# A change to a kernel

A Trainium2 kernel in raw Bass. Each change is traced through the code before it is run; then its result is given, and at the end why.

## The inputs

From the reference program:

~~~python
kernel_name = 'mk_cond_resid_d2_seqx_r4_4d42ba'
~~~

The reference program's inputs, by name, type and shape:

~~~text
x: float32 [32, 256, 256]
cond_1024: float32 [32, 256]
L0_cond_base_up: float32 [256, 256]
L0_cond_base_down: float32 [256, 256]
L0_cond_ln_gamma: float32 [256]
L0_cond_ln_beta: float32 [256]
L0_cond_W1: float32 [256, 256]
L0_cond_bias1: float32 [256]
L0_cond_W2: float32 [256, 8192]
L0_cond_bias2: float32 [8192]
L1_cond_W: float32 [256, 512]
L1_cond_b: float32 [256]
L1_cond_alpha: float32 [256]
~~~

## The kernel

This version passes the check below.

~~~python
from contextlib import ExitStack
import concourse.bass as bass
from concourse import mybir
F32 = mybir.dt.float32
BF16 = mybir.dt.bfloat16
F16 = mybir.dt.float16
F32R = mybir.dt.float32r
ACT = mybir.ActivationFunctionType
ALU = mybir.AluOpType
AX = mybir.AxisListType
P = 128
EPS = 1e-5
GATE_BESIDE = {9: ((0, 1, "lh0"),), 10: ((0, 1, "lh1"),), 11: ((1, 1, "lh0"),), 12: ((1, 1, "lh1"),),
               13: ((0, 1, "hl0"),), 14: ((0, 1, "hl1"), (1, 1, "hl"), (0, 0, "hh")),
               15: ((0, 0, "lh"), (0, 0, "hl"), (1, 0, "hh"), (1, 0, "lh"), (1, 0, "hl"))}
GATE_ALONE = {9: ((0, 1, "lh"), (1, 1, "lh")), 10: ((0, 1, "hl"),), 11: ((1, 1, "hl"), (0, 0, "hh")),
              12: ((1, 0, "hh"), (0, 0, "lh")), 13: ((1, 0, "lh"), (0, 0, "hl")), 14: ((1, 0, "hl"),)}
WARM_UP = 20
VARIANCE = 6
def build(nc, x, cond, base_up, base_down, gamma, beta, W1, bias1, W2, bias2, W, b, alpha, out):
    B, T, D = x.shape
    C = D // P
    R = W2.shape[1] // (4 * D)
    TB = 512 // B
    NBLK = T // TB
    TOK = B * TB
    BG = P // R
    G = B // BG
    HALF = TOK // 2
    TILE_B = P // TB
    TILES = TOK // P
    assert C == 2 and G == 2 and TILES == 4 and NBLK % 2 == 0 and NBLK >= 6
    with ExitStack() as ctx:
        def sb(name, shape, dt=F32):
            return ctx.enter_context(nc.sbuf_tensor(name, shape, dt))
        def bank(name):
            return ctx.enter_context(nc.psum_tensor(name, [P, 512], F32))
        def sem(name):
            return ctx.enter_context(nc.semaphore(name))
        pre_gate = [[bank(f"pre_gate{p}{m}") for m in range(C)] for p in range(2)]
        mlp = [bank(f"mlp{m}") for m in range(C)]
        spare = bank("spare")
        turn = bank("turn")
        ident = sb("ident", [P, P])
        mask = sb("mask", [P, TILE_B, TB])
        w_nat = sb("w_nat", [P, C, 2 * D])
        wT = sb("wT", [P, 2 * C, D])
        wh_rest = sb("wh_rest", [P, C, D])
        wh_part = sb("wh_part", [P, 3, C, D], BF16)
        down = sb("down", [P, C, D])
        up_nat = sb("up_nat", [P, C, D])
        upT = sb("upT", [P, C, D])
        down_hi, down_lo = (sb(f"down_{w}", [P, C, D], F32R) for w in ("hi", "lo"))
        up_hi, up_lo = (sb(f"up_{w}", [P, C, D], F32R) for w in ("hi", "lo"))
        wz_hi, wz_lo = (sb(f"wz_{w}", [P, C, D], F32R) for w in ("hi", "lo"))
        ones_bf = sb("ones_bf", [P, TOK], BF16)
        b_rows = sb("b_rows", [P, D])
        b_rest = sb("b_rest", [P, D])
        b_hi = sb("b_hi", [P, D], BF16)
        b_mid = sb("b_mid", [P, D], BF16)
        b_part = sb("b_part", [P, D], BF16)
        w1 = sb("w1", [P, C, D])
        w2 = sb("w2", [P, 2, 2, C, 4, P * R // 2])
        biasT = sb("biasT", [P, 4, C, R])
        w_all = sb("w_all", [P, 2, P * R])
        adapt = sb("adapt", [P, 4, C, B, R])
        a1T = sb("a1T", [P, G, D])
        b2T = sb("b2T", [P, G, D])
        cond_sb = sb("cond_sb", [B, D])
        cond_sq = sb("cond_sq", [B, D])
        cond_n = sb("cond_n", [B, D])
        stat = sb("stat", [B, 8])
        cols = sb("cols", [P, 4, C])
        leak_col = sb("leak_col", [P, C])
        condT = sb("condT", [P, C, B])
        cT = sb("cT", [P, C, B])
        hidT0 = sb("hidT0", [P, C, B])
        x_nat = sb("x_nat", [P, 2, TILES, D])
        xT = sb("xT", [P, 2, C, TOK])
        u_sb = sb("u_sb", [P, G, 2, P])
        v_sb = sb("v_sb", [P, G, 2, P])
        x_hi, x_lo = (sb(f"x_{w}", [P, C, TOK], F32R) for w in ("hi", "lo"))
        hid = sb("hid", [P, C, TOK])
        hid_hi, hid_lo = (sb(f"hid_{w}", [P, C, TOK], F32R) for w in ("hi", "lo"))
        z_hi, z_lo = (sb(f"z_{w}", [P, C, TB, B], F32R) for w in ("hi", "lo"))
        zp = sb("zp", [P, 2, C, TB, B, 2])
        h_all = sb("h_all", [P, 2, C, TB, B])
        yT = w2[:, 0, 0, 0, :, :].rearrange("p g n -> p (g n)").rearrange("p (a c t) -> p a c t", a=2, c=C)
        y_nat = w2[:, 0, 0, 1, :, :].rearrange("p g n -> p (g n)").rearrange("p (a q d) -> p a q d", a=2, q=TILES)
        gl = sb("gl", [P, C, B, 2])
        pre = [sb("pre0", [P, B, 2]), spare[:, 0:2 * B].rearrange("p (b j) -> p b j", j=2)]
        h_hi = sb("h_hi", [P, C, B], F16)
        h_lo = sb("h_lo", [P, C, B], F16)
        s_small, s_b, s_w, s_base, s_w1, s_bias2, s_x0 = (sem(n) for n in (
            "small_landed", "b_landed", "w_landed", "base_landed", "w1_landed", "bias2_landed", "cond_landed"))
        s_w2 = [[sem(f"w2_landed{j}{k}") for k in range(C)] for j in range(4)]
        s_zero = sem("zeroed")
        s_parts = sem("weight_parts_ready")
        s_ident, s_mask = sem("ident_ready"), sem("mask_ready")
        s_dve, s_act = sem("dve_chain"), sem("act_chain")
        s_prep_pe, s_prep_ev = sem("prep_matmul"), sem("prep_evacuated")
        s_wgen, s_wcopy = sem("adapters_made"), sem("adapters_copied")
        s_wturn, s_adapt = sem("adapters_turned"), sem("adapters_ready")
        s_rows_ps, s_rows = sem("adapter_rows_turned"), sem("adapter_rows_ready")
        s_pairs = sem("pairs_cleared")
        s_normed, s_cond = sem("conditioning_normed"), sem("conditioning_ready")
        s_hid0 = sem("adapter_hidden_ready")
        x_landed = [sem(f"x_landed{p}") for p in range(2)]
        y_stored = [sem(f"y_stored{p}") for p in range(2)]
        x_turned, x_copied = sem("x_turned"), sem("x_copied")
        y_turned, y_copied = sem("y_turned"), sem("y_copied")
        u_made, u_masked = sem("u_made"), sem("u_masked")
        v_made, v_masked = sem("v_made"), sem("v_masked")
        mid_made, hid_made = sem("mid_made"), sem("hid_made")
        mlp_made, z_made = sem("mlp_made"), sem("z_made")
        y_made = sem("y_made")
        x_hi_made, x_lo_made = sem("x_hi_made"), sem("x_lo_made")
        hid_hi_made, hid_lo_made = sem("hid_hi_made"), sem("hid_lo_made")
        z_hi_made, z_lo_made = sem("z_hi_made"), sem("z_lo_made")
        gate_in, gate_out = sem("gate_in"), sem("gate_out")
        pre_made = sem("pre_made")
        hi_made, h_made, lo_made = sem("hi_made"), sem("h_made"), sem("lo_made")
        leaked = sem("leaked")
        def wait(eng, s, value):
            if not isinstance(value, int) or value > 0:
                eng.wait_ge(s, value)
        def landed(n, p):
            return 8 * TILES * (n - p) + 16 * TILES
        def each_block(eng, body, peeled=2):
            for n in (0, 1):
                body(n, n, 0, n + 2 < NBLK, True, n >= 1)
            with eng.Fori(1, (NBLK - peeled) // 2) as i:
                for p in range(2):
                    body(2 * i + p, p, i, True, True, True)
            for n in range(NBLK - peeled, NBLK):
                body(n, n % 2, n // 2, n + 2 < NBLK, n + 1 < NBLK, True)
        block = ctx.enter_context(nc.Block())
        @block.sync
        def _(sp):
            def load_x(n, p):
                for q in range(TILES):
                    sp.dma_start(x_nat[:, p, q, :],
                                  x[q * TILE_B:(q + 1) * TILE_B, bass.ds(n * TB, TB), :]
                                  ).then_inc(x_landed[p], 16)
            def store_y(n, p, half):
                for q in (2 * half, 2 * half + 1):
                    sp.dma_start(out[q * TILE_B:(q + 1) * TILE_B, bass.ds(n * TB, TB), :],
                                 y_nat[:, p, q, :]).then_inc(y_stored[p], 16)
            def load_w2(stage, piece):
                view = W2.rearrange("(k p) (t g j n) -> k t j p g n", p=P, t=2, g=4, j=2)
                for k in range(C):
                    sp.dma_start(w2[:, stage, piece, k, :, :], view[k, 1 - stage, piece]
                                 ).then_inc(s_w2[2 * stage + piece][k], 16)
            sp.dma_start(cond_sb[:, :], cond).then_inc(s_x0, 16)
            load_x(0, 0)
            for i, v in enumerate((gamma, beta, bias1, alpha)):
                sp.dma_start(cols[:, i, :], v.rearrange("(c p) -> p c", p=P),
                             allow_slow_non_contiguous=True).then_inc(s_small, 16)
            load_x(1, 1)
            load_w2(0, 0)
            load_w2(0, 1)
            load_w2(1, 0)
            load_w2(1, 1)
            def body(n, p, i, front, mid, back):
                if not isinstance(n, int) or n + 3 < NBLK:
                    sp.wait_ge(x_turned, 2 * (n + 2))
                    load_x(n + 3, 1 - p)
                if back:
                    for half in range(2):
                        wait(sp, y_copied, 4 * (n - 1) + 2 * half + 2)
                        store_y(n - 1, 1 - p, half)
            sp.wait_ge(x_turned, 2)
            load_x(2, 0)
            each_block(sp, body, peeled=4)
            for half in range(2):
                sp.wait_ge(y_copied, 4 * (NBLK - 1) + 2 * half + 2)
                store_y(NBLK - 1, (NBLK - 1) % 2, half)
            for p in range(2):
                sp.wait_ge(y_stored[p], 16 * TILES * NBLK // 2)
        @block.gpsimd
        def _(pool):
            pool.memset(ident[:, :], 0.0).then_inc(s_ident, 1)
            pool.wait_ge(s_ident, 1)
            pool.affine_select(out=ident[:, :], in_=ident[:, :], compare_op=ALU.not_equal, fill=1.0,
                               base=0, pattern=[[-1, P]], channel_multiplier=1).then_inc(s_ident, 1)
            pool.dma_start(w_nat[:, :, :], W.rearrange("(c p) n -> p c n", p=P)).then_inc(s_w, 16)
            pool.dma_start(up_nat[:, :, :], base_up.rearrange("(c p) n -> p c n", p=P)).then_inc(s_base, 16)
            pool.dma_start(down[:, :, :], base_down.rearrange("(c p) n -> p c n", p=P)).then_inc(s_base, 16)
            pool.dma_start(w1[:, :, :], W1.rearrange("(c p) n -> p c n", p=P)).then_inc(s_w1, 16)
            pool.memset(mask[:, :, :], 1.0).then_inc(s_mask, 1)
            pool.wait_ge(s_mask, 1)
            for rows in (slice(0, P // 2), slice(P // 2, P)):
                pool.affine_select(out=mask[rows], in_=mask[rows], compare_op=ALU.is_ge, fill=0.0,
                                   base=0, pattern=[[-R, TILE_B], [0, TB]], channel_multiplier=1).then_inc(s_mask, 1)
            pool.wait_ge(s_mask, 3)
            for rows in (slice(0, P // 2), slice(P // 2, P)):
                pool.affine_select(out=mask[rows], in_=mask[rows], compare_op=ALU.is_ge, fill=0.0,
                                   base=R - 1, pattern=[[R, TILE_B], [0, TB]], channel_multiplier=-1).then_inc(s_mask, 1)
            pool.wait_ge(s_mask, 5)
            pool.memset(zp[:, :, :, :, :, 0].rearrange("p a c s b -> p (a c s b)"), 0.0).then_inc(s_pairs, 1)
        @block.tensor
        def _(pe):
            def turn_x(n, p, half):
                if half == 0:
                    pe.wait_ge(x_landed[p], landed(n, p))
                    wait(pe, x_copied, 4 * n)
                    wait(pe, x_hi_made, 4 * (n - 2))
                    wait(pe, y_copied, 4 * (n - 3))
                else:
                    pe.wait_ge(x_copied, 4 * n + 2)
                    wait(pe, x_hi_made, 4 * (n - 2) + 2 if not isinstance(n, int) or n >= 2 else 0)
                for c in range(C):
                    for q in range(2):
                        mm = pe.transpose(turn[:, (2 * c + q) * P:(2 * c + q + 1) * P],
                                          x_nat[:, p, 2 * half + q, c * P:(c + 1) * P], ident[:, :])
                mm.then_inc(x_turned, 1)
            def turn_y(n, p, half):
                pe.wait_ge(y_made, 4 * n + 2 * half + 2)
                if half == 0:
                    pe.wait_ge(x_copied, 4 * min(n + 4, NBLK) if isinstance(n, int) else 4 * (n + 4))
                    pe.wait_ge(x_hi_made, 4 * min(n + 2, NBLK - 2) if isinstance(n, int) else 4 * (n + 2))
                else:
                    pe.wait_ge(y_copied, 4 * n + 2)
                for q in range(2):
                    for c in range(C):
                        t0 = (2 * half + q) * P
                        mm = pe.transpose(turn[:, (2 * q + c) * P:(2 * q + c + 1) * P],
                                          yT[:, p, c, t0:t0 + P], ident[:, :])
                mm.then_inc(y_turned, 1)
            def project(q, src, g, made, bnk):
                for k in range(C):
                    for j in range(2):
                        t0, b0 = (2 * g + j) * P, (2 * g + j) * TILE_B
                        mm = pe.matmul(bnk[j * P // 2:(j + 1) * P // 2, g * P:(g + 1) * P],
                                       adapt[:, q, k, b0:b0 + TILE_B, :]
                                       .rearrange("p b r -> p (b r)"),
                                       src[:, k, t0:t0 + P], start=(k == 0), stop=(k == C - 1))
                if g == G - 1:
                    mm.then_inc(made, 1)
            def project_x(n, p, g, bnk=mlp[1]):
                if g == 0:
                    pe.wait_ge(x_copied, 4 * (n + 1))
                    if bnk is not spare:
                        pe.wait_ge(z_made, 4 * (n - 1) + 2)
                project(2, xT[:, p, :, :], g, u_made, bnk)
            def project_hid(n, g, bnk=mlp[0]):
                if g == 0:
                    pe.wait_ge(hid_made, 4 * (n + 1))
                    wait(pe, hid_hi_made, 4 * (n - 1) + 2 if bnk is not spare else 0)
                project(1, hid[:, :, :], g, v_made, bnk)
            def product(out_cols, weights, src, m, k, start=False, stop=False):
                return pe.matmul(out_cols, weights[:, k, m * P:(m + 1) * P], src, start=start, stop=stop,
                                 skip_group_check=True)
            def down_base_f32(p, m, k, bank):
                product(bank[:, :], down, xT[:, p, k, :], m, k, start=(k == 0))
            def up_base_f32(m, k):
                product(mlp[m][:, :], upT, hid[:, k, :], m, k, start=(k == 0))
            def parts_product(bank, w_hi, w_lo, src_hi, src_lo, m, k, part, opens):
                half = slice(0, TOK) if len(part) == 2 else slice(int(part[2]) * HALF, (int(part[2]) + 1) * HALF)
                product(bank[:, half], w_lo if part[:2] == "lh" else w_hi,
                        (src_lo if part[:2] == "hl" else src_hi)[:, half], m, k,
                        start=(opens and k == 0 and part in ("hh", "hh0")))
            def down_base(n, m, k, parts):
                for part in parts:
                    if part == "hh":
                        pe.wait_ge(x_hi_made, 4 * (n - 1))
                        if k == 0 and m == 0:
                            pe.wait_ge(z_made, 4 * n)
                        if k == 0 and m == 1:
                            pe.wait_ge(u_masked, 4 * (n + 1))
                    if part[:2] == "hl":
                        pe.wait_ge(x_lo_made, 4 * (n - 1))
                    parts_product(mlp[m], down_hi, down_lo, x_hi[:, k, :], x_lo[:, k, :], m, k, part, True)
            def up_base(n, m, k, parts):
                for part in parts:
                    if part == "hh" and k == 0:
                        pe.wait_ge(hid_hi_made, 4 * n)
                        if m == 0:
                            pe.wait_ge(v_masked, 4 * (n + 1))
                    if part[:2] == "hl":
                        pe.wait_ge(hid_lo_made, 4 * (n - 1) + 2 * (k + 1))
                    parts_product(mlp[m], up_hi, up_lo, hid_hi[:, k, :], hid_lo[:, k, :], m, k, part, True)
            def down_adapter(n, m, groups=(0, 1), banks=mlp):
                pe.wait_ge(u_masked, 4 * (n + 1))
                for g in groups:
                    mm = pe.matmul(banks[m][:, g * HALF:(g + 1) * HALF], b2T[:, g, m * P:(m + 1) * P],
                                   u_sb[:, g, :, :].rearrange("p j t -> p (j t)"), start=False, stop=(g == G - 1), skip_group_check=True)
                if G - 1 in groups:
                    mm.then_inc(mid_made, 1)
            def up_adapter(n, m, groups=(0, 1)):
                pe.wait_ge(v_masked, 4 * (n + 1))
                for g in groups:
                    mm = pe.matmul(mlp[m][:, g * HALF:(g + 1) * HALF], a1T[:, g, m * P:(m + 1) * P],
                                   v_sb[:, g, :, :].rearrange("p j t -> p (j t)"), start=False, stop=(g == G - 1), skip_group_check=True)
                if G - 1 in groups:
                    mm.then_inc(mlp_made, 1)
            def gate_bias(n, p, m):
                wait(pe, gate_out, 2 * TB * (n - 1))
                pe.matmul(pre_gate[p][m][:, :], b_part[:, m * P:(m + 1) * P], ones_bf[:, :],
                          start=True, stop=False, skip_group_check=True)
            def gate_z_f32(m, k, half, stop=False):
                pe.wait_ge(z_made, 4 - 2 * k)
                steps = slice(half * TB // 2, (half + 1) * TB // 2)
                return product(pre_gate[0][m][:, half * HALF:(half + 1) * HALF], wT[:, C:2 * C, :],
                               zp[:, 0, k, steps, :, 1].rearrange("p s b -> p (s b)"), m, k, stop=stop)
            def gate_z(n, p, m, k, parts):
                for part in parts:
                    if part[:2] == "hl":
                        pe.wait_ge(z_lo_made, 4 * n - 2 * k)
                    else:
                        pe.wait_ge(z_hi_made, 4 * n - 2 * k)
                    parts_product(pre_gate[p][m], wz_hi, wz_lo,
                                  z_hi[:, k, :, :].rearrange("p s b -> p (s b)"),
                                  z_lo[:, k, :, :].rearrange("p s b -> p (s b)"), m, k, part, False)
            def side_work(s, n, p, front, mid, back):
                q = 1 - p
                if front and s == 0:
                    turn_x(n + 2, p, 0)
                if front and s == 3:
                    turn_x(n + 2, p, 1)
                if mid and s == 0:
                    project_hid(n + 1, 0)
                if mid and s == 1:
                    project_hid(n + 1, 1)
                    up_base(n + 1, 1, 0, ("hh", "lh"))
                if mid and s == 2:
                    up_base(n + 1, 1, 0, ("hl",))
                    up_base(n + 1, 1, 1, ("hh", "lh", "hl0"))
                    gate_bias(n + 1, q, 0)
                if mid and s == 3:
                    up_base(n + 1, 1, 1, ("hl1",))
                    up_base(n + 1, 0, 0, ("hh", "lh"))
                if mid and s == 4:
                    up_adapter(n + 1, 1)
                    up_base(n + 1, 0, 0, ("hl0",))
                if mid and s == 5:
                    up_base(n + 1, 0, 0, ("hl1",))
                    up_base(n + 1, 0, 1, ("hh", "lh", "hl"))
                    gate_bias(n + 1, q, 1)
                if mid and s == 6:
                    up_adapter(n + 1, 0)
                if front and s == 7:
                    project_x(n + 2, p, 0)
                if back and s == 7:
                    turn_y(n - 1, q, 0)
                if front and s == 8:
                    project_x(n + 2, p, 1)
                if mid and s == 8:
                    gate_z(n + 1, q, 0, 1, ("hh",))
                    gate_z(n + 1, q, 1, 1, ("hh",))
                if front and s == 9:
                    down_base(n + 2, 0, 0, ("hh", "lh", "hl"))
                    down_base(n + 2, 0, 1, ("hh",))
                if front and s == 10:
                    down_base(n + 2, 0, 1, ("lh", "hl"))
                if back and s == 10:
                    turn_y(n - 1, q, 1)
                if front and s == 11:
                    down_base(n + 2, 1, 0, ("hh", "lh", "hl"))
                    down_base(n + 2, 1, 1, ("hh",))
                if front and s == 12:
                    down_adapter(n + 2, 0)
                if front and s == 13:
                    down_base(n + 2, 1, 1, ("lh", "hl"))
                    down_adapter(n + 2, 1, (0,))
                if front and s == 14:
                    down_adapter(n + 2, 1, (1,))
                if mid:
                    for m, k, part in (GATE_BESIDE if front else GATE_ALONE).get(s, ()):
                        gate_z(n + 1, q, m, k, (part,))
                if not back and s in (0, 1, 2, 3):
                    pe.wait_ge(gate_out, 2 * s + s % 2 + 1)
                    gate_z_f32(s % 2, s // 2, 1)
            def step(n, p, s):
                if not (isinstance(n, int) and n == 0 and s == 0):
                    done = 2 * (TB * n + s) - 2
                    for k in range(C):
                        pe.wait_ge(hi_made, done + k + 1)
                        for m in range(C):
                            for w in range(3):
                                pe.matmul(pre_gate[p][m][:, s * B:(s + 1) * B],
                                          wh_part[:, w, k, m * P:(m + 1) * P], h_hi[:, k, :],
                                          start=False, stop=False, skip_group_check=True)
                    for k in range(C):
                        pe.wait_ge(lo_made, done + k + 1)
                        for m in range(C):
                            for w in range(2):
                                mm = pe.matmul(pre_gate[p][m][:, s * B:(s + 1) * B],
                                               wh_part[:, w, k, m * P:(m + 1) * P], h_lo[:, k, :],
                                               start=False, stop=(k == C - 1 and w == 1),
                                               skip_group_check=True)
                            if k == C - 1:
                                mm.then_inc(gate_in, 1)
            def turned(dst, src, n_in=P):
                pe.transpose(dst, src, ident[0:n_in, 0:n_in]).then_inc(s_prep_pe, 1)
            pe.wait_ge(s_ident, 2)
            for _ in range(WARM_UP):
                pe.transpose(mlp[0][:, 0:P], ident[:, :], ident[:, :])
            pe.wait_ge(s_w, 16)
            for i in range(2 * C):
                for j in range(C):
                    c0 = ((i % 2) * C + j) * P
                    mm = pe.transpose(pre_gate[0][i // 2][:, c0:c0 + P],
                                      w_nat[:, j, i * P:(i + 1) * P], ident[:, :])
                if i % 2:
                    mm.then_inc(s_prep_pe, 1)
            pe.wait_ge(s_base, 32)
            for i in range(C):
                for j in range(C):
                    mm = pe.transpose(spare[:, (i * C + j) * P:(i * C + j + 1) * P],
                                      up_nat[:, j, i * P:(i + 1) * P], ident[:, :])
            mm.then_inc(s_prep_pe, 1)
            turn_x(0, 0, 0)
            pe.wait_ge(s_normed, 1)
            for c in range(C):
                turned(pre_gate[1][0][:, c * B:(c + 1) * B], cond_sb[:, c * P:(c + 1) * P], B)
            for c in range(C):
                turned(pre_gate[1][0][:, (C + c) * B:(C + c + 1) * B],
                       cond_n[:, c * P:(c + 1) * P], B)
            turn_x(0, 0, 1)
            pe.wait_ge(s_w1, 16)
            pe.wait_ge(s_cond, 1)
            for m in range(C):
                for k in range(C):
                    mm = pe.matmul(pre_gate[1][1][:, m * B:(m + 1) * B], w1[:, k, m * P:(m + 1) * P],
                                   cT[:, k, :], start=(k == 0), stop=(k == C - 1))
            mm.then_inc(s_prep_pe, 1)
            def make_adapters(stage, piece):
                for k in range(C):
                    pe.wait_ge(s_w2[2 * stage + piece][k], 16)
                    for g in range(4):
                        mm = pe.matmul(pre_gate[0][piece][g * B:(g + 1) * B, :], hidT0[:, k, :],
                                       w2[:, stage, piece, k, g, :],
                                       start=(k == 0), stop=(k == C - 1), tile_position=(0, g * B))
                mm.then_inc(s_wgen, 1)
            def turn_adapters(stage, banks):
                pe.wait_ge(s_wcopy, 2 * (stage + 1))
                if stage == 1:
                    pe.wait_ge(u_masked, 8)
                wv = w_all[:, stage, :].rearrange("p (d r) -> p d r", r=R)
                for rh in range(2):
                    for r in range(4):
                        mm = pe.transpose(banks[rh][:, r * P:(r + 1) * P], wv[:, :, 4 * rh + r], ident[:, :])
                    mm.then_inc(s_wturn, 1)
            def turn_rows(stage, q, bnk):
                pe.wait_ge(s_adapt, 2 * (stage + 1))
                for g in range(G):
                    for c in range(C):
                        c0 = (g * C + c) * P
                        mm = pe.transpose(bnk[:, c0:c0 + P],
                                          adapt[:, q, c, g * BG:(g + 1) * BG, :].rearrange("p b r -> p (b r)"),
                                          ident[:, :])
                mm.then_inc(s_rows_ps, 1)
            pe.wait_ge(x_copied, 4)
            for m in range(C):
                for k in range(C):
                    down_base_f32(0, m, k, mlp[m])
            pe.wait_ge(s_prep_ev, 3)
            pe.wait_ge(s_hid0, 1)
            turn_x(1, 1, 0)
            make_adapters(0, 0)
            turn_x(1, 1, 1)
            pe.wait_ge(x_copied, 8)
            for k in range(C):
                down_base_f32(1, 0, k, pre_gate[1][0])
            make_adapters(0, 1)
            down_base_f32(1, 1, 0, pre_gate[1][1])
            turn_adapters(0, (turn, spare))
            down_base_f32(1, 1, 1, pre_gate[1][1])
            turn_rows(0, 3, pre_gate[0][0])
            for g in range(G):
                project_x(0, 0, g, spare)
            pe.wait_ge(s_rows, 1)
            for m in range(C):
                down_adapter(0, m)
            for g in range(G):
                project_x(1, 1, g, spare)
            make_adapters(1, 0)
            make_adapters(1, 1)
            pe.wait_ge(hid_made, 4)
            for k in range(C):
                up_base_f32(0, k)
            turn_adapters(1, (turn, spare))
            for k in range(C):
                up_base_f32(1, k)
            pe.wait_ge(s_adapt, 4)
            for g in range(G):
                project_hid(0, g, spare)
            turn_rows(1, 0, pre_gate[0][1])
            for m in range(C):
                down_adapter(1, m, banks=pre_gate[1])
            pe.wait_ge(s_rows, 2)
            for m in (1, 0):
                up_adapter(0, m)
            for m in range(C):
                gate_bias(0, 0, m)
            for m in range(C):
                for k in range(C):
                    pe.matmul(pre_gate[0][m][:, 0:B], wT[:, k, m * P:(m + 1) * P], condT[:, k, :],
                              start=False, stop=False, skip_group_check=True)
            for k in (1, 0):
                for m in range(C):
                    mm = gate_z_f32(m, k, 0, stop=(k == 0))
                    if k == 0:
                        mm.then_inc(gate_in, 1)
            def body(n, p, i, front, mid, back):
                for s in range(TB):
                    step(n, p, s)
                    side_work(s, n, p, front, mid, back)
            pe.wait_ge(s_parts, 3)
            each_block(nc.tensor, body)
            turn_y(NBLK - 1, (NBLK - 1) % 2, 0)
            turn_y(NBLK - 1, (NBLK - 1) % 2, 1)
        @block.scalar
        def _(act):
            def copy_x(n, p, half, c):
                if c == 0:
                    act.wait_ge(x_turned, 2 * n + half + 1)
                    wait(act, z_made, 4 * (n - 1))
                act.activation(xT[:, p, c, half * HALF:(half + 1) * HALF],
                               turn[:, c * HALF:(c + 1) * HALF], ACT.Copy).then_inc(x_copied, 1)
            def copy_x_hi(n, half, c):
                if half == 0 and c == 0:
                    wait(act, mid_made, 2 * n if not isinstance(n, int) or n > 2 else 0)
                act.activation(x_hi[:, c, half * HALF:(half + 1) * HALF],
                               turn[:, c * HALF:(c + 1) * HALF], ACT.Copy).then_inc(x_hi_made, 1)
            def gelu_hi_piece(n, m, half, banks=mlp):
                c0 = half * HALF
                act.activation(hid_hi[:, m, c0:c0 + HALF], banks[m][:, c0:c0 + HALF],
                               ACT.Gelu).then_inc(hid_hi_made, 1)
            def z_hi_piece(n, p, m, g):
                act.wait_ge(z_made, 4 * n + 2 * (1 - m) + g + 1)
                bs = slice(g * BG, (g + 1) * BG)
                act.activation(z_hi[:, m, :, bs], zp[:, p, m, :, bs, 1], ACT.Copy).then_inc(z_hi_made, 1)
            def copy_y(n, p, half, q):
                if q == 0:
                    act.wait_ge(y_turned, 2 * n + half + 1)
                    if half == 0:
                        wait(act, y_stored[p], 8 * TILES * (n - p))
                act.activation(y_nat[:, p, 2 * half + q, :], turn[:, q * D:(q + 1) * D],
                               ACT.Copy).then_inc(y_copied, 1)
            def gelu_piece(n, m, half, banks=mlp):
                if half == 0:
                    act.wait_ge(mid_made, 2 * n + m + 1)
                c0 = half * HALF
                act.activation(hid[:, m, c0:c0 + HALF], banks[m][:, c0:c0 + HALF],
                               ACT.Gelu).then_inc(hid_made, 1)
            def step(n, p, s):
                t2 = 2 * (TB * n + s)
                for c in range(C):
                    act.wait_ge(gate_in, t2 + c + 1)
                    act.activation(gl[:, c, :, 0], pre_gate[p][c][:, s * B:(s + 1) * B],
                                   ACT.Tanh, scale=0.5).then_inc(gate_out, 1)
                for c in range(C):
                    act.wait_ge(pre_made, t2 + c + 1)
                    act.activation(h_hi[:, c, :], pre[c][:, :, 1], ACT.Tanh).then_inc(hi_made, 1)
                    act.activation(h_all[:, p, c, s, :], pre[c][:, :, 1], ACT.Tanh).then_inc(h_made, 1)
            def side_work(s, n, p, front, mid, back):
                q = 1 - p
                for i in range(2):
                    if mid and back and s == 0:
                        gelu_hi_piece(n + 1, 1, i)
                    if front and s in (1, 4):
                        copy_x(n + 2, p, s // 4, i)
                    if front and s in (2, 5):
                        copy_x_hi(n + 2, s // 5, i)
                    if mid and s in (7, 9):
                        z_hi_piece(n + 1, q, 1 - s // 9, i)
                    if back and s in (8, 11):
                        copy_y(n - 1, q, s // 11, i)
                    if front and s in (13, 15):
                        gelu_piece(n + 2, s // 15, i)
                    if front and s == 14:
                        gelu_hi_piece(n + 2, 0, i)
            act.wait_ge(s_zero, 1)
            for i in range(3):
                nc.scalar.dma_start(b_rows[32 * i:32 * i + 1, :],
                                    b.rearrange("(a d) -> a d", a=1)).then_inc(s_b, 16)
            nc.scalar.dma_start(biasT[:, :, :, :], bias2.rearrange("(q c p r) -> p q c r", q=4, c=C, p=P)
                                ).then_inc(s_bias2, 16)
            act.wait_ge(s_dve, VARIANCE)
            act.activation(stat[:, 3:4], stat[:, 2:3], ACT.Sqrt).then_inc(s_act, 1)
            for c in range(C):
                copy_x(0, 0, 0, c)
            for c in range(C):
                copy_x(0, 0, 1, c)
            act.wait_ge(s_prep_pe, 8)
            act.wait_ge(s_small, 16 * 4)
            for m in range(C):
                last = act.activation(hidT0[:, m, :], pre_gate[1][1][:, m * B:(m + 1) * B], ACT.Gelu,
                                      bias=cols[:, 2, m:m + 1])
            last.then_inc(s_hid0, 1)
            def copy_adapters(stage):
                act.wait_ge(s_wgen, 2 * stage + 1)
                act.activation(w_all[:, stage, 0:512], pre_gate[0][0][:, :], ACT.Copy).then_inc(s_wcopy, 1)
            for c in range(C):
                copy_x(1, 1, 0, c)
            copy_adapters(0)
            for c in range(C):
                copy_x(1, 1, 1, c)
            for m in range(C):
                for half in range(2):
                    gelu_piece(0, m, half)
            copy_adapters(1)
            act.wait_ge(s_rows_ps, 2)
            act.activation(a1T[:, :, :].rearrange("p g n -> p (g n)"), pre_gate[0][1][:, :],
                           ACT.Copy).then_inc(s_rows, 1)
            act.wait_ge(v_made, 1)
            act.wait_ge(mid_made, 4)
            for m in range(C):
                for half in range(2):
                    gelu_piece(1, m, half, pre_gate[1])
                    gelu_hi_piece(1, m, half, pre_gate[1])
            def body(n, p, i, front, mid, back):
                wait(act, y_made, 4 * (n - 1))
                for s in range(TB):
                    step(n, p, s)
                    side_work(s, n, p, front, mid, back)
            each_block(nc.scalar, body)
            for half in range(2):
                for q in range(2):
                    copy_y(NBLK - 1, (NBLK - 1) % 2, half, q)
        @block.vector
        def _(dve):
            def mask_piece(n, made, masked, dst, bnk, g, j):
                if g == 0 and j == 0:
                    dve.wait_ge(made, n + 1)
                rows = slice(j * P // 2, (j + 1) * P // 2)
                dve.tensor_tensor(dst[rows, g, j, :], bnk[rows, g * P:(g + 1) * P],
                                  mask[rows, :, :].rearrange("p b s -> p (b s)"), ALU.mult).then_inc(masked, 1)
            def y_piece(n, p, g, c):
                if g == 0 and c == 0:
                    dve.wait_ge(h_made, 2 * TB * (n + 1))
                    wait(dve, y_turned, 2 * (n - 1))
                bs = slice(g * BG, (g + 1) * BG)
                dve.scalar_tensor_tensor(
                    yT[:, p, c, g * HALF:(g + 1) * HALF].rearrange("p (b s) -> p b s", b=BG),
                    zp[:, p, c, :, bs, 1].rearrange("p s b -> p b s"), 2.0,
                    h_all[:, p, c, :, bs].rearrange("p s b -> p b s"), ALU.mult, ALU.add).then_inc(y_made, 1)
            def z_piece(n, p, m, g):
                if g == 0:
                    dve.wait_ge(mlp_made, 2 * n + 2 - m)
                    if m == 1:
                        wait(dve, y_made, 4 * (n - 1))
                c0 = g * HALF
                dve.scalar_tensor_tensor(
                    zp[:, p, m, :, g * BG:(g + 1) * BG, 1].rearrange("p s b -> p b s"),
                    mlp[m][:, c0:c0 + HALF].rearrange("p (b s) -> p b s", b=BG), 0.5,
                    xT[:, p, m, c0:c0 + HALF].rearrange("p (b s) -> p b s", b=BG),
                    ALU.mult, ALU.add).then_inc(z_made, 1)
            def lo_part(dst, full, hi, made):
                dve.tensor_tensor(dst, full, hi.bitcast(F32), ALU.subtract).then_inc(made, 1)
            def x_lo_piece(n, p, half, c):
                dve.wait_ge(x_hi_made, 4 * (n - 2) + 2 * half + c + 1)
                cols_ = slice(half * HALF, (half + 1) * HALF)
                lo_part(x_lo[:, c, cols_], xT[:, p, c, cols_], x_hi[:, c, cols_], x_lo_made)
            def hid_lo_piece(n, m, half):
                dve.wait_ge(hid_hi_made, 4 * (n - 1) + 2 * m + half + 1)
                cols_ = slice(half * HALF, (half + 1) * HALF)
                lo_part(hid_lo[:, m, cols_], hid[:, m, cols_], hid_hi[:, m, cols_], hid_lo_made)
            def z_lo_piece(n, p, m, g):
                dve.wait_ge(z_hi_made, 4 * (n - 1) + 2 * (1 - m) + g + 1)
                bs = slice(g * BG, (g + 1) * BG)
                lo_part(z_lo[:, m, :, bs], zp[:, p, m, :, bs, 1], z_hi[:, m, :, bs], z_lo_made)
            def leak_h(c, state, p, s):
                dve.scalar_tensor_tensor(gl[:, c, :, 1], state, leak_col[:, c:c + 1],
                                         zp[:, p, c, s, :, 1], ALU.mult, ALU.add).then_inc(leaked, 1)
            def step(n, p, s, front, mid, back):
                t = TB * n + s
                for c in range(C):
                    dve.wait_ge(gate_out, 2 * t + c + 1)
                    dve.wait_ge(leaked, 2 * t + c + 1)
                    dve.tensor_tensor_scan(pre[c][:, :, :].rearrange("p b j -> p (b j)"),
                                           zp[:, p, c, s, :, :].rearrange("p b j -> p (b j)"),
                                           gl[:, c, :, :].rearrange("p b j -> p (b j)"),
                                           0.0, ALU.mult, ALU.add).then_inc(pre_made, 1)
                side_work(s, n, p, front, mid, back)
                for c in range(C):
                    dve.wait_ge(h_made, 2 * t + c + 1)
                    dve.tensor_tensor(h_lo[:, c, :], h_all[:, p, c, s, :], h_hi[:, c, :],
                                      ALU.subtract).then_inc(lo_made, 1)
                if not (isinstance(n, int) and t == T - 1):
                    if s == TB - 1:
                        dve.wait_ge(z_made, 4 * (n + 2))
                    for c in range(C):
                        leak_h(c, h_all[:, p, c, s, :], *((p, s + 1) if s < TB - 1 else (1 - p, 0)))
            def side_work(s, n, p, front, mid, back):
                q = 1 - p
                if back and s == 0:
                    y_piece(n - 1, q, 0, 0)
                if mid and s == 1:
                    hid_lo_piece(n + 1, 1, 0)
                if mid and s == 2:
                    for j in range(2):
                        mask_piece(n + 1, v_made, v_masked, v_sb, mlp[0], 0, j)
                if back and s in (3, 4):
                    y_piece(n - 1, q, 1, s - 3)
                if mid and s in (5, 6):
                    z_piece(n + 1, q, 1, s - 5)
                if mid and s == 7:
                    z_piece(n + 1, q, 0, 0)
                if mid and s == 8:
                    z_lo_piece(n + 1, q, 1, 0)
                if front and s == 9:
                    for j in range(2):
                        mask_piece(n + 2, u_made, u_masked, u_sb, mlp[1], 0, j)
                if mid and s in (11, 12):
                    z_lo_piece(n + 1, q, 0, s - 11)
                if front and s == 15:
                    hid_lo_piece(n + 2, 0, 0)
            def late_side_work(s, n, p, front, mid, back):
                q = 1 - p
                if back and s == 0:
                    y_piece(n - 1, q, 0, 1)
                if mid and s == 1:
                    hid_lo_piece(n + 1, 1, 1)
                if mid and s == 2:
                    for j in range(2):
                        mask_piece(n + 1, v_made, v_masked, v_sb, mlp[0], 1, j)
                if front and s in (3, 4):
                    x_lo_piece(n + 2, p, 0, s - 3)
                if front and s in (5, 6):
                    x_lo_piece(n + 2, p, 1, s - 5)
                if mid and s == 7:
                    z_piece(n + 1, q, 0, 1)
                if mid and s == 8:
                    z_lo_piece(n + 1, q, 1, 1)
                if front and s == 9:
                    for j in range(2):
                        mask_piece(n + 2, u_made, u_masked, u_sb, mlp[1], 1, j)
                if front and s == 15:
                    hid_lo_piece(n + 2, 0, 1)
            chain = [0]
            def link(ins):
                chain[0] += 1
                ins.then_inc(s_dve, 1)
                dve.wait_ge(s_dve, chain[0])
            dve.memset(b_rows[:, :], 0.0).then_inc(s_zero, 1)
            dve.wait_ge(s_x0, 16)
            link(dve.tensor_reduce(stat[:, 0:1], cond_sb[:, :], AX.X, ALU.add))
            link(dve.tensor_scalar(stat[:, 1:2], stat[:, 0:1], 1.0 / D, None, ALU.mult))
            link(dve.tensor_scalar(cond_n[:, :], cond_sb[:, :], stat[:, 1:2], None, ALU.subtract))
            link(dve.tensor_tensor(cond_sq[:, :], cond_n[:, :], cond_n[:, :], ALU.mult))
            link(dve.tensor_reduce(stat[:, 5:6], cond_sq[:, :], AX.X, ALU.add))
            link(dve.tensor_scalar(stat[:, 2:3], stat[:, 5:6], 1.0 / D, EPS, ALU.mult, ALU.add))
            dve.wait_ge(s_act, 1)
            link(dve.reciprocal(stat[:, 4:5], stat[:, 3:4]))
            dve.tensor_scalar(cond_n[:, :], cond_n[:, :], stat[:, 4:5], None, ALU.mult).then_inc(s_normed, 1)
            dve.wait_ge(s_prep_pe, 2)
            dve.tensor_copy(wT[:, 0:C, :].rearrange("p c n -> p (c n)"), pre_gate[0][0][:, :]).then_inc(s_prep_ev, 1)
            dve.tensor_scalar(wT[:, C:2 * C, :].rearrange("p c n -> p (c n)"), pre_gate[0][1][:, :], 2.0, None,
                              ALU.mult).then_inc(s_prep_ev, 1)
            dve.wait_ge(s_prep_pe, 3)
            dve.tensor_copy(upT[:, :, :].rearrange("p c n -> p (c n)"), spare[:, :]).then_inc(s_prep_ev, 1)
            dve.wait_ge(s_small, 16 * 4)
            dve.wait_ge(s_prep_pe, 7)
            dve.tensor_copy(condT[:, :, :].rearrange("p c b -> p (c b)"), pre_gate[1][0][:, 0:C * B])
            for c in range(C):
                last = dve.tensor_scalar(cT[:, c, :], pre_gate[1][0][:, (C + c) * B:(C + c + 1) * B],
                                         cols[:, 0, c:c + 1], cols[:, 1, c:c + 1], ALU.mult, ALU.add)
            last.then_inc(s_cond, 1)
            link(dve.memset(ones_bf[:, :], 1.0))
            link(dve.memset(u_sb[:, :, :, :].rearrange("p g j t -> p (g j t)"), 0.0))
            link(dve.memset(v_sb[:, :, :, :].rearrange("p g j t -> p (g j t)"), 0.0))
            link(dve.tensor_scalar(leak_col[:, :], cols[:, 3, :], -1.0, 1.0, ALU.mult, ALU.add))
            link(dve.tensor_copy(wh_part[:, 0, :, :], wT[:, 0:C, :]))
            link(dve.tensor_tensor(wh_rest[:, :, :], wT[:, 0:C, :], wh_part[:, 0, :, :], ALU.subtract))
            link(dve.tensor_copy(wh_part[:, 1, :, :], wh_rest[:, :, :]))
            link(dve.tensor_tensor(wh_part[:, 2, :, :], wh_rest[:, :, :], wh_part[:, 1, :, :], ALU.subtract))
            dve.wait_ge(s_b, 16 * 3)
            link(dve.memset(b_part[:, :], 0.0))
            link(dve.tensor_copy(b_hi[:, :], b_rows[:, :]))
            link(dve.tensor_tensor(b_rest[:, :], b_rows[:, :], b_hi[:, :], ALU.subtract))
            link(dve.tensor_copy(b_mid[:, :], b_rest[:, :]))
            link(dve.tensor_copy(b_part[0:1, :], b_hi[0:1, :]))
            link(dve.tensor_copy(b_part[32:33, :], b_mid[32:33, :]))
            link(dve.tensor_tensor(b_part[64:65, :], b_rest[64:65, :], b_mid[64:65, :], ALU.subtract))
            dve.wait_ge(s_base, 32)
            dve.wait_ge(s_prep_ev, 3)
            for hi, lo, full in ((down_hi, down_lo, down[:, :, :]), (up_hi, up_lo, upT[:, :, :]),
                                 (wz_hi, wz_lo, wT[:, C:2 * C, :])):
                link(dve.tensor_copy(hi[:, :, :], full))
                dve.tensor_tensor(lo[:, :, :], full, hi[:, :, :].bitcast(F32), ALU.subtract).then_inc(s_parts, 1)
            def copy_adapters(stage):
                dve.wait_ge(s_wgen, 2 * stage + 2)
                dve.tensor_copy(w_all[:, stage, 512:1024], pre_gate[0][1][:, :]).then_inc(s_wcopy, 1)
            def add_bias2(stage, banks):
                q0 = 2 - 2 * stage
                for rh in range(2):
                    dve.wait_ge(s_wturn, 2 * stage + rh + 1)
                    r0 = 4 * rh
                    dve.tensor_tensor(
                        adapt[:, q0:q0 + 2, :, :, r0:r0 + 4].rearrange("p q c b r -> p (q c) b r"),
                        banks[rh][:, :].rearrange("p (r e b) -> p e b r", r=4, b=B),
                        biasT[:, q0:q0 + 2, :, r0:r0 + 4].rearrange("p q c (o r) -> p (q c) o r", o=1)
                        .broadcast_to([P, 2 * C, B, 4]), ALU.add).then_inc(s_adapt, 1)
            copy_adapters(0)
            dve.wait_ge(s_bias2, 16)
            add_bias2(0, (turn, spare))
            dve.wait_ge(s_rows_ps, 1)
            dve.tensor_copy(b2T[:, :, :].rearrange("p g n -> p (g n)"), pre_gate[0][0][:, :]).then_inc(s_rows, 1)
            dve.wait_ge(s_mask, 5)
            for n in range(2):
                for g in range(G):
                    for j in range(2):
                        mask_piece(n, u_made, u_masked, u_sb, spare, g, j)
            copy_adapters(1)
            add_bias2(1, (turn, spare))
            for g in range(G):
                for j in range(2):
                    mask_piece(0, v_made, v_masked, v_sb, spare, g, j)
            for m in (1, 0):
                for g in range(G):
                    z_piece(0, 0, m, g)
            for half in range(2):
                hid_lo_piece(1, 0, half)
            dve.wait_ge(s_pairs, 1)
            dve.wait_ge(z_made, 4)
            for c in range(C):
                leak_h(c, condT[:, c, :], 0, 0)
            def body(n, p, i, front, mid, back):
                for s in range(TB):
                    step(n, p, s, front, mid, back)
                    late_side_work(s, n, p, front, mid, back)
            each_block(nc.vector, body)
            for g in range(G):
                for c in range(C):
                    y_piece(NBLK - 1, (NBLK - 1) % 2, g, c)
_INS = ["x", "cond_1024", "L0_cond_base_up", "L0_cond_base_down", "L0_cond_ln_gamma", "L0_cond_ln_beta",
        "L0_cond_W1", "L0_cond_bias1", "L0_cond_W2", "L0_cond_bias2", "L1_cond_W", "L1_cond_b",
        "L1_cond_alpha"]
def kernel(**inputs):
    import numpy as np
    import concourse.bacc as bacc
    from concourse.bass_utils import run_bass_kernel_spmd
    nc = bacc.Bacc("TRN2", target_bir_lowering=False, num_devices=1)
    arrays, args = {}, []
    for name in _INS:
        a = np.ascontiguousarray(inputs[name])
        arrays[f"in_{name}"] = a
        args.append(nc.dram_tensor(f"in_{name}", a.shape, mybir.dt.from_np(a.dtype), kind="ExternalInput").ap())
    shape = inputs["x"].shape
    args.append(nc.dram_tensor("out_0", shape, F32, kind="ExternalOutput").ap())
    build(nc, *args)
    r = run_bass_kernel_spmd(nc, [arrays], core_ids=[0])
    return r.results[0]["out_0"]
~~~

## The check

Each version is built for the chip and then run in the instruction-level simulator with its race detector on. The run must end, and the outputs must be finite and agree with the reference within bounds. A version can fail by a data race, a semaphore race, a deadlock, NaN or inf, wrong values, a read of memory that it has not written, or a refusal by the build. The simulator fills memory that was never written with NaN and refuses most reads of bytes that still belong to an earlier tile. The race detector takes semaphore waits and drains, with what follows from them, as order. Queue order serves between TensorE's matmuls and transposes, except in the row-tile case below; on another engine it does not order a compute instruction's write after an earlier compute instruction's read, whatever the distance. It also counts as data races, when nothing orders them, two engines on one PSUM bank and 32-partition quadrant, reads included; two matmuls from different row tiles of one tiling mode into one bank and quadrant; and two Pool instructions in which different Q7 cores both read or both write the same 16 partitions, the cores being counted from each operand's start partition. A wait on an engine's compute instruction covers its earlier compute instructions. Most reads of SBUF or PSUM bytes last written under another tensor's name are refused, padding included.

## Change 1, to the kernel above

~~~diff
--- before.py
+++ after.py
@@ -29,6 +29,7 @@
     HALF = TOK // 2
     TILE_B = P // TB
     TILES = TOK // P
+    EARLY = 3 * TB // 4 - 1
     assert C == 2 and G == 2 and TILES == 4 and NBLK % 2 == 0 and NBLK >= 6
     with ExitStack() as ctx:
         def sb(name, shape, dt=F32):
@@ -114,6 +115,7 @@
         mid_made, hid_made = sem("mid_made"), sem("hid_made")
         mlp_made, z_made = sem("mlp_made"), sem("z_made")
         y_made = sem("y_made")
+        last_copied = sem("last_copied")
         x_hi_made, x_lo_made = sem("x_hi_made"), sem("x_lo_made")
         hid_hi_made, hid_lo_made = sem("hid_hi_made"), sem("hid_lo_made")
         z_hi_made, z_lo_made = sem("z_hi_made"), sem("z_lo_made")
@@ -172,9 +174,10 @@
             sp.wait_ge(x_turned, 2)
             load_x(2, 0)
             each_block(sp, body, peeled=4)
-            for half in range(2):
-                sp.wait_ge(y_copied, 4 * (NBLK - 1) + 2 * half + 2)
-                store_y(NBLK - 1, (NBLK - 1) % 2, half)
+            sp.wait_ge(y_copied, 4 * (NBLK - 1) + 2)
+            store_y(NBLK - 1, (NBLK - 1) % 2, 0)
+            sp.wait_ge(last_copied, 2)
+            store_y(NBLK - 1, (NBLK - 1) % 2, 1)
             for p in range(2):
                 sp.wait_ge(y_stored[p], 16 * TILES * NBLK // 2)
         @block.gpsimd
@@ -214,17 +217,17 @@
                         mm = pe.transpose(turn[:, (2 * c + q) * P:(2 * c + q + 1) * P],
                                           x_nat[:, p, 2 * half + q, c * P:(c + 1) * P], ident[:, :])
                 mm.then_inc(x_turned, 1)
-            def turn_y(n, p, half):
+            def turn_y(n, p, half, bnk=turn):
                 pe.wait_ge(y_made, 4 * n + 2 * half + 2)
                 if half == 0:
                     pe.wait_ge(x_copied, 4 * min(n + 4, NBLK) if isinstance(n, int) else 4 * (n + 4))
                     pe.wait_ge(x_hi_made, 4 * min(n + 2, NBLK - 2) if isinstance(n, int) else 4 * (n + 2))
-                else:
+                elif bnk is turn:
                     pe.wait_ge(y_copied, 4 * n + 2)
                 for q in range(2):
                     for c in range(C):
                         t0 = (2 * half + q) * P
-                        mm = pe.transpose(turn[:, (2 * q + c) * P:(2 * q + c + 1) * P],
+                        mm = pe.transpose(bnk[:, (2 * q + c) * P:(2 * q + c + 1) * P],
                                           yT[:, p, c, t0:t0 + P], ident[:, :])
                 mm.then_inc(y_turned, 1)
             def project(q, src, g, made, bnk):
@@ -510,7 +513,7 @@
             pe.wait_ge(s_parts, 3)
             each_block(nc.tensor, body)
             turn_y(NBLK - 1, (NBLK - 1) % 2, 0)
-            turn_y(NBLK - 1, (NBLK - 1) % 2, 1)
+            turn_y(NBLK - 1, (NBLK - 1) % 2, 1, mlp[0])
         @block.scalar
         def _(act):
             def copy_x(n, p, half, c):
@@ -617,9 +620,8 @@
                     step(n, p, s)
                     side_work(s, n, p, front, mid, back)
             each_block(nc.scalar, body)
-            for half in range(2):
-                for q in range(2):
-                    copy_y(NBLK - 1, (NBLK - 1) % 2, half, q)
+            for q in range(2):
+                copy_y(NBLK - 1, (NBLK - 1) % 2, 0, q)
         @block.vector
         def _(dve):
             def mask_piece(n, made, masked, dst, bnk, g, j):
@@ -628,15 +630,17 @@
                 rows = slice(j * P // 2, (j + 1) * P // 2)
                 dve.tensor_tensor(dst[rows, g, j, :], bnk[rows, g * P:(g + 1) * P],
                                   mask[rows, :, :].rearrange("p b s -> p (b s)"), ALU.mult).then_inc(masked, 1)
-            def y_piece(n, p, g, c):
+            def add_y(n, p, g, c, s0=0, s1=TB):
                 if g == 0 and c == 0:
-                    dve.wait_ge(h_made, 2 * TB * (n + 1))
+                    dve.wait_ge(h_made, 2 * (TB * n + s1))
                     wait(dve, y_turned, 2 * (n - 1))
                 bs = slice(g * BG, (g + 1) * BG)
-                dve.scalar_tensor_tensor(
-                    yT[:, p, c, g * HALF:(g + 1) * HALF].rearrange("p (b s) -> p b s", b=BG),
-                    zp[:, p, c, :, bs, 1].rearrange("p s b -> p b s"), 2.0,
-                    h_all[:, p, c, :, bs].rearrange("p s b -> p b s"), ALU.mult, ALU.add).then_inc(y_made, 1)
+                return dve.scalar_tensor_tensor(
+                    yT[:, p, c, g * HALF:(g + 1) * HALF].rearrange("p (b s) -> p b s", b=BG)[:, :, s0:s1],
+                    zp[:, p, c, s0:s1, bs, 1].rearrange("p s b -> p b s"), 2.0,
+                    h_all[:, p, c, s0:s1, bs].rearrange("p s b -> p b s"), ALU.mult, ALU.add)
+            def y_piece(n, p, g, c):
+                add_y(n, p, g, c).then_inc(y_made, 1)
             def z_piece(n, p, m, g):
                 if g == 0:
                     dve.wait_ge(mlp_made, 2 * n + 2 - m)
@@ -710,6 +714,8 @@
                     hid_lo_piece(n + 2, 0, 0)
             def late_side_work(s, n, p, front, mid, back):
                 q = 1 - p
+                if not mid and s in (11, 12, 13, 14):
+                    add_y(n, p, (s - 11) // 2, s % 2 ^ 1, 0, EARLY)
                 if back and s == 0:
                     y_piece(n - 1, q, 0, 1)
                 if mid and s == 1:
@@ -823,9 +829,14 @@
                     step(n, p, s, front, mid, back)
                     late_side_work(s, n, p, front, mid, back)
             each_block(nc.vector, body)
+            last, p = NBLK - 1, (NBLK - 1) % 2
             for g in range(G):
                 for c in range(C):
-                    y_piece(NBLK - 1, (NBLK - 1) % 2, g, c)
+                    add_y(last, p, g, c, EARLY, TB).then_inc(y_made, 1)
+            dve.wait_ge(y_stored[p], 8 * TILES * (last - p))
+            dve.wait_ge(y_turned, 2 * NBLK)
+            for q in range(2):
+                dve.tensor_copy(y_nat[:, p, 2 + q, :], mlp[0][:, q * D:(q + 1) * D]).then_inc(last_copied, 1)
 _INS = ["x", "cond_1024", "L0_cond_base_up", "L0_cond_base_down", "L0_cond_ln_gamma", "L0_cond_ln_beta",
         "L0_cond_W1", "L0_cond_bias1", "L0_cond_W2", "L0_cond_bias2", "L1_cond_W", "L1_cond_b",
         "L1_cond_alpha"]
~~~

### Trace

1. Hunks in diff order.
 - `EARLY = 3 * TB // 4 - 1`, a Python constant.
 - New semaphore `last_copied`.
 - SP tail: half 0 of the last block waits `y_copied`, half 1 waits `last_copied` 2.
 - `turn_y` gains `bnk`; half 1 skips the `y_copied` wait when the bank is not `turn`.
 - PE tail: half 1 goes into `mlp[0]`.
 - ACT tail: copies half 0 only.
 - DVE: `y_piece` splits into `add_y` (step range, no increment) and a wrapper.
 - `late_side_work`: four unsignalled `add_y` calls at s = 11..14 when `not mid`.
 - DVE tail: four `add_y` over EARLY..TB, two waits, and two `tensor_copy` from `mlp[0]` into `y_nat`.

2. Sizes. C = 2 gives D = 256. Side-work tables reach s = 15 and `tile_position=(0, g * B)` with four groups fits B = 32. So TB = 16, TOK = 512, HALF = 256, BG = 16, R = 8, TILE_B = 8, EARLY = 11. NBLK is even, so the last block L = NBLK-1 has p = 1.

3. Which blocks run the early pieces? `each_block` gives `mid` as True for n = 0, 1 and in the Fori, and `n + 1 < NBLK` in the peeled pair. Only L has it False, with n an integer. Indices `(s - 11) // 2, s % 2 ^ 1`, where `%` binds before `^`: s=11 gives (0,0), s=12 (0,1), s=13 (1,0), s=14 (1,1). All four (g, c) pairs appear once. Each covers steps 0..10; the tail covers 11..15. Together that is 16 steps with no gap.

4. Is `h_all` ready for the early read? s=11 waits `h_made >= 2*(16L+11)`, so steps 0..10 are finished. DVE's own step 11 has already waited `h_made` 2(16L+11)+2. The pieces at s = 12..14 have no wait of their own, but follow those waits in DVE's stream. ACT does not rewrite `h_all[:, 1]` for steps 0..10 after this, as L is the last block.

5. Is `zp` ready, being written by DVE itself? `z_piece` for L increments `z_made`. DVE at the last step of block L-1 executes `dve.wait_ge(z_made, 4 * (n + 2))` with n = L-1, which is 4(L+1), all pieces of blocks 0..L. The same-engine read after write has its wait.

6. Does the early write of `yT[:, 1]` hit a reader? The previous reader is `turn_y(L-2)`. The (0,0) piece waits `y_turned >= 2(L-1)`, which counts both halves of blocks 0..L-2. In block L, PE at s = 7 and 10 turns block L-1 from slot q = 0, other bytes. Could the wait hang? `turn_y(L-2)` runs in block L-1 at s = 7 and 10, before this point.

7. Early pieces have no increment; does PE know they finished? PE waits `y_made >= 4L+2`, met by the tail pieces (0,0) and (0,1) on the same engine, and a wait covers that engine's earlier instructions. Early and late writes touch disjoint step columns. They are also separated by a chain: the scan of step 15 follows the s=14 piece and increments `pre_made`, ACT waits on it, makes h, and DVE waits `h_made`. Count of `y_made`: block L-1 ends at 4L, and four tail increments give 4L+4, which half 1 needs.

8. Operand forms. `yT` rearranged to [P, 16, 16] and cut `[:, :, s0:s1]` has partition plus two free dims, as do the inputs. These are fp32 SBUF accesses starting at partition 0. The cut only shortens the inner dimension, so it is legal.

9. `turn` for half 0: its last reader is `copy_y(L-1)` half 1, on ACT at s = 11 of block L. `y_made` 4L+2 follows DVE's wait `h_made >= 2*(16L+16)`, and ACT's later h covers that copy. The tail `add_y` keeps this wait because `s1=TB`. Closed.

10. `mlp[0]` for half 1: who used it last? DVE read it in `z_piece(L, 1, 0, g)` during block L-1 at s = 7. ACT's last gelu read was `gelu_hi_piece(n+2, 0)` with n = L-2. Both precede `y_made` 4L+4: DVE directly, ACT through `h_made`. PE's own accumulation into it is earlier in the queue. No other engine touches this bank until `y_turned` moves. Transposes overwrite all 512 columns, so stale sums cannot enter.

11. Is the dropped `y_copied` wait needed? It protected `turn` from being overwritten while ACT reads half 0. Half 1 now writes another bank, so PE on `mlp[0]` and ACT on `turn` never share one; the Trainium skill's PSUM page makes collisions a matter of bank and quadrant. Ordinary calls keep `bnk is turn` and therefore the wait.

12. DVE reads `mlp[0]` after `y_turned >= 2 * NBLK`. Each block increments twice, so this is exactly the final increment of half 1. ACT waits 2L+1 for half 0, as before. Columns: transposes write (2q+c)*128, and the copy takes q*256..q*256+255 into `y_nat[:, 1, 2 + q, :]`, the tile with t0 = (2+q)*128. Rows and channels agree. DVE may read PSUM, one input only.

13. `y_nat[:, 1, 2+q]` reuse: DVE waits `y_stored[1] >= 32*(L-1)`. Stores of blocks 1, 3, ..., L-2 are (L-1)/2 blocks of 64, exactly 32(L-1). Can the half-0 stores of L supply some of that count, leaving an old store unfinished? Those are issued after `y_copied` reaches 4L+2, and ACT's copy ran only after the same `y_stored` wait in `copy_y(L, 1, 0, 0)`. All older increments therefore precede any new one, so the value is reached by one fixed set. The DMA page's warning about partial counts from two transfers in flight does not apply. The older ACT writes of these bytes are ordered through those stores.

14. SP: `y_copied` now ends at 4L+2, which is what SP awaits. `last_copied` ends at 2 after both DVE copies, matching the wait before the half-1 stores. Final `y_stored` totals remain 64 per block, 32*NBLK per slot. No remaining wait asks `y_copied` for 4L+4.

15. Could the tail cycle? DVE increments `y_made` before its waits; PE then turns both halves without ACT; ACT copies half 0; DVE copies half 1; SP stores both. There is no backward edge. The local names `last, p` are set after their earlier uses, and the helpers take `p` as a parameter. One more semaphore stays below the 256 on the core, of which some are reserved.

16. The riskiest new access is the DVE write of `y_nat[:, 1, 2 + q, :]` beside in-flight half-0 stores on the same counter. It is closed by `dve.wait_ge(y_stored[p], 8 * TILES * (last - p))` together with ACT's identical wait before those stores. The reused bank `mlp[0]` is closed by `y_made` 4L+4. No fault remains in the traced lines, so the forecast is a pass.

Verdict before the run: it passes the check (chance of passing: 92 in 100).

### Result

The version passed the check.

## Why change 1 passed

A near version failed with a data race:

~~~text
RaceCondition: Single-core race (core 0)
WRITE(w2) without proper synchronization with prior op READ(w2) that updates y_stored1 to 432, but this WRITE only waited on y_stored1 >= 384. The prior op is SDMA packets on HWDGE queue of SP (qSPDynamicHW) engines 0,1,2,3,4,5,6,7 (#131 on engine 0).
Prior Instruction I-242 :  SP DMACopy wait:S[y_copied]>=56 out=[dt.float32@out_0_set+1101824:[[65536, 8], [256, 16], [1, 256]]] in=[dt.float32@w2_set+3584:[[16384, 128], [1, 1], [1, 256]]] queue=qSPDynamicHW mode=Copy oob_is_err=True cce_op=AluOpType.bypass single_packet=False ant_dge_precooked=False  update:S[y_stored1]+=16
[cut]
~~~

From that version to this one:

~~~diff
--- before.py
+++ after.py
@@ -834,4 +834,5 @@
                 for c in range(C):
                     add_y(last, p, g, c, EARLY, TB).then_inc(y_made, 1)
+            dve.wait_ge(y_stored[p], 8 * TILES * (last - p))
             dve.wait_ge(y_turned, 2 * NBLK)
             for q in range(2):
~~~

The riskiest access is the DVE `tensor_copy` into `y_nat[:, p, 2 + q, :]`. DVE now overwrites bytes that the stores of two blocks earlier read. ACT used to copy this half after its own wait in `copy_y`, `wait(act, y_stored[p], 8 * TILES * (n - p))`. Moving the copy to DVE leaves that protection behind, and `dve.wait_ge(y_turned, 2 * NBLK)` does not replace it, because PE's half 1 no longer waits on `y_copied`.

The version keeps it right with `dve.wait_ge(y_stored[p], 8 * TILES * (last - p))`. The near version lacks only this line. Its message names an SP store that waits `y_copied` >= 56, which is 4·13 + 4: block 13, half 1. That store reads `w2`, the tensor behind `y_nat`, and brings `y_stored1` to 432. The write knew only 384, which is 32·12, the count ACT's block-13 copy had waited for. The message's output offset (row 16, time 208) also gives block 13, so the last block is 15 and the added wait is 32·14 = 448. Blocks 1, 3, ..., 13 make seven times 64, also 448, so both half-1 stores are covered. The message does not print the writer; it is likely the DVE copy. The rule, from the check and this message, is that a write must be ordered after the earlier DMA read.

On a chip. No chip run of this version is shown, and a pass in the simulator leaves that open.

The trace in hindsight. The forecast was right. Step 13 decided it: it found the reuse of `y_nat[:, 1, 2+q]`, counted the older stores as 32(L-1), which is 448 for L = 15, and asked whether the last block's half-0 stores could fill the count early. ACT's equal wait before those stores closes that. Step 16 named the same access and wait, and the near version's race confirms their importance. Step 2 inferred TB = 16 from the tables and tile positions; the message's offsets agree. The pass settles, for the checker, the unsignalled early pieces of steps 3 to 7 and the reused bank of steps 10 to 12.

To carry over. When a copy into a buffer that DMAs store from moves to another engine, check that the new engine, directly or through a chain of waits, is ordered after the older stores' full count; a wait left on the old engine helps only if the new one waits on something after it.
